# A change to a kernel

A Trainium2 kernel in raw Bass for eight cores. Each change is traced through the code before it is run; then its result is given, and at the end why.

## The inputs

From the reference program:

~~~python
kernel_name = 'mk_prb_d1_jaxref_2048_6bf8cc'
~~~

The reference program's inputs, by name, type and shape, before any split over the cores:

~~~text
L0_attn_x: float32 [4, 4096, 2048]
L0_attn_w_qkv: float32 [6144, 2048]
L0_attn_b_qkv: float32 [6144]
L0_attn_w_out: float32 [2048, 2048]
L0_attn_b_out: float32 [2048]
L0_ffn_gate_w: int32 [8192, 2048]
L0_ffn_gate_scale: float32 [8192]
L0_ffn_up_w: int32 [8192, 2048]
L0_ffn_up_scale: float32 [8192]
L0_ffn_down_w: int32 [2048, 8192]
L0_ffn_down_scale: float32 [2048]
~~~

## The kernel

This version passes the check below.

~~~python
import numpy as np
from contextlib import ExitStack
import concourse.bass as bass
import concourse.mybir as mybir
from concourse.bass_utils import run_bass_kernel_spmd
F32 = mybir.dt.float32
BF16 = mybir.dt.bfloat16
I32 = mybir.dt.int32
AF = mybir.ActivationFunctionType
ALU = mybir.AluOpType
CH = 128
FC = 512
EPS = 1e-5
SBUF0 = 16512
def build_program(D, I, T):
    H = D // CH
    HC = D // 128
    NCH = T // CH
    NIB = I // 128
    NP = H // 2
    NFB = D // 128
    NS2 = NP * NCH
    TH = T // 2
    NG = 2 * NIB
    RING = 8
    LEAD = 6
    SEQ = [(0, t) for t in range(LEAD)]
    for t in range(NCH):
        SEQ += [(1, t)] + ([(0, t + LEAD)] if t + LEAD < NCH else [])
    SEQ += [(p, t) for p in range(2, NP) for t in range(NCH)]
    POS = {pt: n for n, pt in enumerate(SEQ)}
    OWN0, OWNS, LAG = POS[(0, NCH - 1)] + 1, 5, 3
    nc = bass.Bass("TRN2", target_bir_lowering=False)
    def inp(name, shape, dt=F32):
        return nc.dram_tensor(name, shape, dt, kind="ExternalInput").ap()
    xp = inp("xp", [T, D])
    xm = inp("xm", [T, D])
    xmT = inp("xmT", [D, T])
    wkv = inp("wkv", [NP, 128, HC * FC])
    wq = inp("wq", [NP, 128, HC * 256])
    wo = inp("wo", [NFB, 128, HC * 128])
    gw = inp("gw", [NIB, 128, HC * 128], I32)
    uw = inp("uw", [NIB, 128, HC * 128], I32)
    dw = inp("dw", [NFB, 4, 128, NIB // 4 * 128], I32)
    bkv = inp("bkv", [NP, 128, FC])
    bq = inp("bq", [128, H])
    bo = inp("bo", [128, NFB])
    dsc = inp("dsc", [128, NFB])
    gs = inp("gs", [128, NIB])
    us = inp("us", [128, NIB])
    maskc = inp("maskc", [128, 1])
    slope_sq = inp("slope_sq", [1, H])
    posk = inp("posk", [128, 1])
    pospre = inp("pospre", [128, NCH])
    posp1 = inp("posp1", [128, CH])
    diffcT = inp("diffcT", [128, CH])
    causT = inp("causT", [128, CH])
    identf = inp("identf", [128, 128])
    outT = nc.dram_tensor("outT", [D, T], F32, kind="ExternalOutput").ap()
    xb_s = nc.dram_tensor("xb_s", [128, HC * TH], BF16, kind="Internal").ap()
    res_s = nc.dram_tensor("res_s", [D, T], F32, kind="Internal").ap()
    with ExitStack() as ctx:
        def at(name, off, shape, dtype):
            return nc.alloc_sbuf_tensor_at(name, shape, dtype, offset=SBUF0 + off)
        xnO = at("xnO", 0, [128, 2 * HC * TH], BF16)
        xnP = at("xnP", 65536, [128, HC * T], BF16)
        attnT = at("attnT", 65536, [128, H * T], BF16)
        hT = at("hT", 32768, [128, NIB * TH], BF16)
        wkvb = [at(f"wkvb{i}", 131072 + 16384 * i, [128, HC * FC], BF16) for i in range(2)]
        wkvc = at("wkvc", 32768, [128, HC * FC], BF16)
        xt = [at(f"xt{i}", (163840, 172032, 49152, 57344)[i], [128, D], F32) for i in range(4)]
        xnt = [at(f"xnt{i}", 180224 + 4096 * i, [128, D], BF16) for i in range(2)]
        wqb = at("wqb", 163840, [128, HC * 256], BF16)
        qT = at("qT", 172032, [128, 2 * T], BF16)
        dctmp = at("dctmp", 172032, [128, 3 * CH], F32)
        dmask = at("dmask", 180224, [128, H * CH], BF16)
        dqf = at("dqf", 184320, [128, H * CH], BF16)
        S = at("S", 188416, [128, H * CH], F32)
        ring = [at(f"ring{i}", 163840 + 4096 * i, [128, HC * 128], BF16) for i in range(RING)]
        bias = [at(f"bias{i}", 196608 + 2048 * i, [128, FC], F32) for i in range(2)]
        kvs = [at(f"kvs{i}", 200704 + 1024 * i, [128, FC], BF16) for i in range(4)]
        ro = [at(f"ro{i}", 131072 + 8192 * i, [128, T], F32) for i in range(4)]
        rt = [at(f"rt{i}", 196608 + 2048 * i, [128, FC], F32) for i in range(2)]
        xr = [at(f"xr{i}", 200704 + 2048 * i, [128, FC], F32) for i in range(2)]
        onesf = at("onesf", 200704, [1, 128], F32)
        slp = at("slp", 201216, [1, H], F32)
        kd = [at(f"kd{i}", 204800 + 512 * i, [128, 256], BF16) for i in range(2)]
        kT = [at(f"kT{i}", 205824 + 512 * i, [128, 256], BF16) for i in range(2)]
        scT = [at(f"scT{i}", 206848 + 512 * i, [128, 256], BF16) for i in range(2)]
        qd = [at(f"qd{i}", 207872 + 512 * i, [128, 256], BF16) for i in range(2)]
        sg = [at(f"sg{i}", 204800 + 2048 * i, [128, FC], F32) for i in range(2)]
        Sbf = [at(f"Sbf{i}", 208896 + 512 * i, [128, 256], BF16) for i in range(3)]
        c0 = 210432
        wpre = at("wpre", c0, [128, H * NCH], F32)
        gssb = at("gssb", c0, [128, NIB], F32)
        ussb = at("ussb", c0 + 256, [128, NIB], F32)
        identb = at("identb", c0 + 1024, [128, 128], BF16)
        slb = at("slb", c0 + 1280, [128, H], F32)
        nslb = at("nslb", c0 + 1344, [128, H], F32)
        lamc = at("lamc", c0 + 1408, [128, H], F32)
        dkh = at("dkh", c0 + 1472, [128, H], F32)
        bqsb = at("bqsb", c0 + 1536, [128, H], F32)
        bosb = at("bosb", c0 + 1600, [128, NFB], F32)
        dscsb = at("dscsb", c0 + 1664, [128, NFB], F32)
        ppre = at("ppre", c0 + 1728, [128, NCH], F32)
        st6 = [at(f"st6_{i}", c0 + 1792 + 96 * i, [128, 24], F32) for i in range(4)]
        mv = [at(f"mv{i}", c0 + 2176 + 32 * i, [128, 8], F32) for i in range(4)]
        pk = at("pk", c0 + 2304, [128, 1], F32)
        mcol = at("mcol", c0 + 2336, [128, 1], F32)
        epsc = at("epsc", c0 + 2368, [128, 1], F32)
        PS = ctx.enter_context(nc.psum_tensor("PS", [128, 8 * FC], F32))
        def bank(i):
            return PS[:, i * FC:(i + 1) * FC]
        PROJ = (0, 1, 6, 7)
        PT = [bank(2).bitcast(BF16), bank(3).bitcast(BF16)]
        B_TR, B_SC, B_DS, B_AO = bank(2).bitcast(BF16), bank(3), bank(4), bank(5)
        def sem(name):
            return ctx.enter_context(nc.semaphore(name))
        s_slope, s_const, s_const2, s_ident = (
            sem("s_slope"), sem("s_const"), sem("s_const2"), sem("s_ident"))
        s_ones, s_slp, s_slbp, s_slb, s_wpre = (
            sem("s_ones"), sem("s_slp"), sem("s_slbp"), sem("s_slb"), sem("s_wpre"))
        s_x = [sem(f"s_x{i}") for i in range(4)]
        s_dv = sem("s_dv")
        s_var, s_std, s_nmr = sem("s_var"), sem("s_std"), sem("s_nmr")
        s_nrm = sem("s_nrm")
        s_T0, s_T1 = sem("s_T0"), sem("s_T1")
        s_e0, s_e1 = sem("s_e0"), sem("s_e1")
        s_w = [[sem(f"s_w{i}_{k}") for k in range(4)] for i in range(3)]
        s_b = [sem("s_b0"), sem("s_b1")]
        s_kv, s_kve, s_kd, s_sa, s_Si = (
            sem("s_kv"), sem("s_kve"), sem("s_kd"), sem("s_sa"), sem("s_Si"))
        s_dc, s_dcx, s_dm = sem("s_dc"), sem("s_dcx"), sem("s_dm")
        s_gus, s_xsv, s_xb = sem("s_gus"), sem("s_xsv"), sem("s_xb")
        s_wq, s_q, s_qe = sem("s_wq"), sem("s_q"), sem("s_qe")
        s_tr, s_kT, s_dS, s_S, s_cast = (
            sem("s_tr"), sem("s_kT"), sem("s_dS"), sem("s_S"), sem("s_cast"))
        s_scp, s_scT, s_qd, s_at, s_ae = (
            sem("s_scp"), sem("s_scT"), sem("s_qd"), sem("s_at"), sem("s_ae"))
        s_rl = [sem(f"s_rl{i}") for i in range(RING)]
        s_ws = sem("s_ws")
        s_op, s_r = sem("s_op"), sem("s_r")
        s_ro = [sem(f"s_ro{i}") for i in range(4)]
        s_rt = [sem(f"s_rt{i}") for i in range(2)]
        s_rs = [sem(f"s_rs{i}") for i in range(2)]
        s_g, s_u, s_sg, s_h = sem("s_g"), sem("s_u"), sem("s_sg"), sem("s_h")
        s_d, s_rx, s_o = sem("s_d"), sem("s_rx"), sem("s_o")
        block = ctx.enter_context(nc.Block())
        xnPv = xnP[:].rearrange("p (c t) -> p c t", t=T)
        xnOv = [xnO[:, hf * HC * TH:(hf + 1) * HC * TH].rearrange("p (c t) -> p c t", t=TH)
                for hf in range(2)]
        wkvv = [w[:].rearrange("p (c f) -> p c f", f=FC) for w in (*wkvb, wkvc)]
        wqv = wqb[:].rearrange("p (c f) -> p c f", f=256)
        ringv = [r[:].rearrange("p (c f) -> p c f", f=128) for r in ring]
        atv = attnT[:].rearrange("p (h t) -> p h t", t=T)
        hv = hT[:].rearrange("p (b t) -> p b t", t=TH)
        qv = qT[:].rearrange("p (h t) -> p h t", t=T)
        def proj_bank(k):
            return bank((PROJ, (2, 3, 4, 5))[k // 4 % 2][k % 4])
        def two(ap):
            return ap.rearrange("p (h c) -> p h c", c=CH)
        def own_tokens(c, lo, n):
            return xnOv[lo // TH][:, c, lo % TH:lo % TH + n]
        def x_buf(n):
            return (n % 4, n // 4) if n < NCH else (n % 2, NCH // 4 + (n - NCH) // 2)
        def kv_buf(j):
            return (1, 0) if j == 0 else (2, 0) if j == 1 else (j % 2, j // 2 - (j + 1) % 2)
        def pair_chunk(n):
            if n < NS2:
                p, t = SEQ[n]
                return p, t, p
            return n // NCH % NP, n % NCH, n // NCH
        def states(m):
            return m // NCH * (NCH - 1) + min(m % NCH + 1, NCH - 1)
        def kv_done(j):
            return POS[(j, NCH - 1)] + 1 if j < NP else NCH * (j + 1)
        def own_slot(slot):
            i, rest = divmod(slot - OWN0, OWNS)
            return i if rest == 0 and 0 <= i < NCH else None
        @block.sync
        def _(sp):
            def load_x(n):
                src, i = (xp, n) if n < NCH else (xm, n - NCH)
                if 4 <= n < NCH:
                    sp.wait_ge(s_nrm, n - 3)
                elif n >= NCH:
                    sp.wait_ge(s_nrm, n - 3 if n < NCH + 2 else n - 1)
                sp.dma_start(out=xt[x_buf(n)[0]][:], in_=src[i * 128:(i + 1) * 128, :]
                             ).then_inc(s_x[x_buf(n)[0]], 16)
            def load_bias(j):
                if j >= 2:
                    sp.wait_ge(s_kve, kv_done(j - 2))
                sp.dma_start(out=bias[j % 2][:], in_=bkv[j % NP, :, :]).then_inc(s_b[j % 2], 16)
            load_x(0)
            load_x(1)
            sp.wait_ge(s_w[kv_buf(0)[0]][1], 16)
            load_bias(0)
            load_x(2)
            sp.wait_ge(s_w[kv_buf(0)[0]][3], 16)
            load_x(3)
            for o, i in ((mcol[:], maskc), (bqsb[:], bq), (bosb[:], bo), (dscsb[:], dsc)):
                sp.dma_start(out=o, in_=i).then_inc(s_const2, 16)
            load_bias(1)
            for n in range(4, NCH + 2):
                load_x(n)
            load_bias(2)
            load_bias(3)
            for slot in range(OWN0, NS2):
                if slot >= 3 * NCH and slot % NCH == 0:
                    load_bias(slot // NCH + 1)
                i = own_slot(slot)
                if i is not None and i + 2 < NCH:
                    load_x(NCH + i + 2)
            sp.wait_ge(s_nrm, 2 * NCH)
            for k, i in enumerate((diffcT, causT, posp1)):
                sp.dma_start(out=dctmp[:, k * CH:(k + 1) * CH], in_=i).then_inc(s_dc, 16)
            sp.wait_ge(s_e0, 2 * NCH)
            sp.wait_ge(s_e1, 2 * NCH)
            sp.dma_start(out=xb_s, in_=xnO[:, HC * TH:2 * HC * TH]).then_inc(s_xsv, 16)
            sp.wait_ge(s_kd, NS2)
            sp.dma_start(out=gssb[:], in_=gs).then_inc(s_gus, 16)
            sp.dma_start(out=ussb[:], in_=us).then_inc(s_gus, 16)
            for j in range(NP + 1, 2 * NP):
                load_bias(j)
            for fb in range(NFB):
                sp.wait_ge(s_r, 4 * (fb + 1))
                sp.dma_start(out=res_s[fb * 128:(fb + 1) * 128, :], in_=ro[fb % 4][:]
                             ).then_inc(s_ro[fb % 4], 16)
            def down_tile(k):
                hf, fb, tb = k // (2 * NFB), k // 2 % NFB, k % 2
                t0 = hf * TH + tb * FC
                return slice(fb * 128, (fb + 1) * 128), slice(t0, t0 + FC)
            def load_d(k):
                rows, cols = down_tile(k)
                if k >= 2:
                    sp.wait_ge(s_rs[k % 2], 32 * (k // 2))
                sp.dma_start(out=rt[k % 2][:], in_=res_s[rows, cols]).then_inc(s_rt[k % 2], 16)
                sp.dma_start(out=xr[k % 2][:], in_=xmT[rows, cols]).then_inc(s_rt[k % 2], 16)
            for i in range(4):
                sp.wait_ge(s_ro[i], 16 * (NFB // 4))
            load_d(0)
            load_d(1)
            sp.wait_ge(s_u, NG)
            sp.dma_start(out=xnO[:, 0:HC * TH], in_=xb_s).then_inc(s_xb, 16)
            for k in range(4 * NFB):
                rows, cols = down_tile(k)
                for o in (0, FC // 2):
                    sp.wait_ge(s_o, 2 * k + (2 if o else 1))
                    sp.dma_start(out=outT[rows, cols.start + o:cols.start + o + FC // 2],
                                 in_=rt[k % 2][:, o:o + FC // 2]).then_inc(s_rs[k % 2], 16)
                if k + 2 < 4 * NFB:
                    load_d(k + 2)
            for i in range(2):
                sp.wait_ge(s_rs[i], 32 * 2 * NFB)
        @block.gpsimd
        def _(pool):
            def load_kv(j):
                if j >= 3:
                    pool.wait_ge(s_kv, kv_done(0 if j == 3 else j - 2))
                i = kv_buf(j)[0]
                q = HC * FC // 4
                for k in range(4):
                    pool.dma_start(out=(*wkvb, wkvc)[i][:, k * q:(k + 1) * q],
                                   in_=wkv[j % NP, :, k * q:(k + 1) * q]).then_inc(s_w[i][k], 16)
            def load_q(p):
                if p:
                    pool.wait_ge(s_q, 8 * p)
                pool.dma_start(out=wqb[:], in_=wq[p, :, :]).then_inc(s_wq, 16)
            pool.dma_start(out=identb[:], in_=identf).then_inc(s_ident, 16)
            load_kv(0)
            pool.wait_ge(s_x[3], 16)
            load_kv(1)
            pool.wait_ge(s_nrm, NCH // 2)
            for j in range(2, NP):
                load_kv(j)
            pool.wait_ge(s_nrm, 2 * NCH)
            load_q(0)
            load_kv(NP)
            load_kv(NP + 1)
            for p in range(NP - 1):
                load_q(p + 1)
                if NP + p + 2 < 2 * NP:
                    load_kv(NP + p + 2)
            def load(n, src):
                pool.dma_start(out=ring[n % RING][:], in_=src).then_inc(s_rl[n % RING], 16)
            pool.wait_ge(s_q, 8 * NP)
            for n in range(NFB):
                if n == 2:
                    pool.wait_ge(s_at, NS2)
                    pool.wait_ge(s_S, states(NS2 - 1))
                if n >= RING:
                    pool.wait_ge(s_op, 4 * (n - RING + 1))
                load(n, wo[n, :, :])
            for hf in range(2):
                n0 = NFB + hf * (2 * NIB + 4 * NFB)
                for ib in range(NIB):
                    if ib >= RING // 2:
                        pool.wait_ge(s_g, hf * NG + 2 * (ib - RING // 2 + 1))
                    elif hf == 0:
                        pool.wait_ge(s_op, 4 * (NFB - RING + 2 * ib + 1))
                    else:
                        pool.wait_ge(s_d, 8 * NFB - 2 * (RING - 2 * ib - 1))
                    load(n0 + 2 * ib, gw[ib, :, :])
                    if ib >= RING // 2:
                        pool.wait_ge(s_u, hf * NG + 2 * (ib - RING // 2 + 1))
                    elif hf == 0:
                        pool.wait_ge(s_op, 4 * (NFB - RING + 2 * ib + 2))
                    else:
                        pool.wait_ge(s_d, 8 * NFB - 2 * (RING - 2 * ib - 2))
                    load(n0 + 2 * ib + 1, uw[ib, :, :])
                for m in range(4 * NFB):
                    if m >= RING:
                        pool.wait_ge(s_d, hf * 8 * NFB + 2 * (m - RING + 1))
                    else:
                        ib = NIB - RING // 2 + m // 2
                        pool.wait_ge((s_g, s_u)[m % 2], hf * NG + 2 * (ib + 1))
                    load(n0 + 2 * NIB + m, dw[m // 4, m % 4, :, :])
        @block.scalar
        def _(act):
            act.dma_start(out=slp[:], in_=slope_sq).then_inc(s_slope, 16)
            act.dma_start(out=pk[:], in_=posk).then_inc(s_const, 16)
            act.dma_start(out=ppre[:], in_=pospre).then_inc(s_const, 16)
            act.wait_ge(s_slope, 16)
            act.activation(slp[:], slp[:], AF.Sqrt).then_inc(s_slp, 1)
            def decays():
                act.wait_ge(s_const, 32)
                act.wait_ge(s_slb, 1)
                act.activation(lamc[:], slb[:], AF.Exp, scale=-float(CH))
                act.activation(dkh[:], slb[:], AF.Exp, scale=pk[:])
                for h in range(H):
                    act.activation(wpre[:, h * NCH:(h + 1) * NCH], ppre[:], AF.Exp,
                                   scale=slb[:, h:h + 1]).then_inc(s_wpre, 1)
            def deviation(n):
                m = mv[n % 4]
                act.wait_ge(s_var, n + 1)
                act.activation(m[:, 2:3], m[:, 1:2], AF.Sqrt, bias=epsc[:]).then_inc(s_std, 1)
            def normalise(n):
                m = mv[n % 4]
                act.wait_ge(s_nmr, n + 1)
                if n >= 2:
                    act.wait_ge(s_T1, n - 1)
                act.activation(xnt[n % 2][:], xt[x_buf(n)[0]][:], AF.Identity, bias=m[:, 4:5],
                               scale=m[:, 3:4]).then_inc(s_nrm, 1)
            def evict_half(n):
                act.wait_ge(s_T1, n + 1)
                src = PT[1].rearrange("p (c t) -> p c t", t=128)
                if n < NCH:
                    dst = xnPv[:, 8:16, n * 128:(n + 1) * 128]
                else:
                    t0 = (n - NCH) * 128
                    dst = xnOv[t0 // TH][:, 8:16, t0 % TH:t0 % TH + 128]
                act.copy(dst, src).then_inc(s_e1, 1)
            deviation(0)
            normalise(0)
            deviation(1)
            evict_half(0)
            normalise(1)
            decays()
            deviation(2)
            for t in range(NCH):
                if t + 1 < NCH:
                    evict_half(t + 1)
                if t + 2 < NCH:
                    normalise(t + 2)
                if t + 3 < NCH:
                    deviation(t + 3)
            for slot in range(OWN0, NS2):
                i = own_slot(slot)
                if i is not None:
                    deviation(NCH + i)
                    normalise(NCH + i)
                i = own_slot(slot - LAG)
                if i is not None:
                    evict_half(NCH + i)
            act.wait_ge(s_const2, 64)
            act.wait_ge(s_dc, 48)
            act.wait_ge(s_T1, 2 * NCH)
            for h in range(H):
                act.activation(dmask[:, h * CH:(h + 1) * CH], dctmp[:, 0:CH], AF.Exp,
                               scale=nslb[:, h:h + 1])
                act.activation(dqf[:, h * CH:(h + 1) * CH], dctmp[:, 2 * CH:3 * CH], AF.Exp,
                               scale=nslb[:, h:h + 1]).then_inc(s_dcx, 1)
            def attention_out(p, pos):
                c = pos - 3
                if 0 <= c < NCH:
                    m = p * NCH + c
                    act.wait_ge(s_at, m + 1)
                    act.copy(atv[:, 2 * p:2 * p + 2, c * CH:(c + 1) * CH],
                             two(B_AO[:, 0:256])).then_inc(s_ae, 1)
            for p in range(NP):
                for i in range(8):
                    act.wait_ge(s_q, 8 * p + i + 1)
                    if p:
                        act.wait_ge(s_at, NCH * (p - 1) + 4 * (i % 4) + 4)
                    elif i == 0:
                        act.wait_ge(s_dm, 1)
                    act.activation(qv[:, i // 4, (i % 4) * FC:(i % 4 + 1) * FC],
                                   bank(PROJ[i % 4]), AF.Identity,
                                   bias=bqsb[:, 2 * p + i // 4:2 * p + i // 4 + 1]).then_inc(s_qe, 1)
                    if p and i < 3:
                        attention_out(p - 1, NCH + i)
                for t in range(NCH):
                    m = p * NCH + t
                    attention_out(p, t)
                    if t == 0:
                        act.wait_ge(s_Si, p + 1)
                    if m:
                        act.wait_ge(s_S, states(m - 1))
                    if m >= 3:
                        act.wait_ge(s_at, m - 2)
                    act.copy(Sbf[m % 3][:], S[:, p * 256:(p + 1) * 256]).then_inc(s_cast, 1)
            for k in range(4 * NFB):
                fb, tg = k // 4, k % 4
                act.wait_ge(s_op, k + 1)
                if tg == 0 and fb >= 4:
                    act.wait_ge(s_ro[fb % 4], 16 * (fb // 4))
                act.activation(ro[fb % 4][:, tg * FC:(tg + 1) * FC], proj_bank(k), AF.Identity,
                               bias=bosb[:, fb:fb + 1]).then_inc(s_r, 1)
                if k < 3:
                    attention_out(NP - 1, NCH + k)
            act.wait_ge(s_gus, 32)
            for hf in range(2):
                for ib in range(NIB):
                    for tb in range(2):
                        n = hf * NG + 2 * ib + tb
                        act.wait_ge(s_g, n + 1)
                        if n >= 2:
                            act.wait_ge(s_h, n - 1)
                        act.activation(sg[n % 2][:], bank(2 * (ib % 2) + tb), AF.Silu,
                                       scale=gssb[:, ib:ib + 1]).then_inc(s_sg, 1)
        @block.vector
        def _(dve):
            chain = [0]
            def step(ins):
                chain[0] += 1
                ins.then_inc(s_dv, 1)
                dve.wait_ge(s_dv, chain[0])
            dve.memset(onesf[:], 1.0)
            dve.memset(epsc[:], float(EPS)).then_inc(s_ones, 1)
            def slopes():
                dve.wait_ge(s_slbp, 1)
                dve.tensor_copy(slb[:], bank(5)[:, 0:H])
                dve.tensor_scalar(nslb[:], bank(5)[:, 0:H], -1.0, None, ALU.mult).then_inc(s_slb, 1)
            def stats(n):
                dve.wait_ge(s_x[x_buf(n)[0]], 16 * (x_buf(n)[1] + 1))
                if n >= 4:
                    dve.wait_ge(s_nrm, n - 3)
                for k in range(4):
                    ins = dve.bn_stats(st6[n % 4][:, 6 * k:6 * k + 6],
                                       xt[x_buf(n)[0]][:, k * FC:(k + 1) * FC])
                step(ins)
                dve.bn_aggr(mv[n % 4][:, 0:2], st6[n % 4][:]).then_inc(s_var, 1)
            def scale(n):
                m = mv[n % 4]
                dve.wait_ge(s_std, n + 1)
                step(dve.reciprocal(m[:, 3:4], m[:, 2:3]))
                dve.scalar_tensor_tensor(m[:, 4:5], m[:, 0:1], -1.0, m[:, 3:4],
                                         ALU.mult, ALU.mult).then_inc(s_nmr, 1)
            def evict_half(n):
                dve.wait_ge(s_T0, n + 1)
                src = PT[0].rearrange("p (c t) -> p c t", t=128)
                if n < NCH:
                    dst = xnPv[:, 0:8, n * 128:(n + 1) * 128]
                else:
                    t0 = (n - NCH) * 128
                    dst = xnOv[t0 // TH][:, 0:8, t0 % TH:t0 % TH + 128]
                dve.tensor_copy(dst, src).then_inc(s_e0, 1)
            def keys_values(n):
                p, t, j = pair_chunk(n)
                dve.wait_ge(s_kv, n + 1)
                if t == 0:
                    dve.wait_ge(s_b[j % 2], 16 * (j // 2 + 1))
                m = n - NS2
                if m < 0 and n >= 4:
                    dve.wait_ge(s_sa, n - 3)
                elif 0 <= m < 4:
                    dve.wait_ge(s_sa, NS2)
                elif m >= 4:
                    dve.wait_ge(s_at, m - 3)
                ring_bank = PROJ[n % 4]
                dve.tensor_tensor(kvs[n % 4][:], bank(ring_bank), bias[j % 2][:], ALU.add
                                  ).then_inc(s_kve, 1)
                dve.wait_ge(s_kve, n + 1)
                if n == 0:
                    dve.wait_ge(s_wpre, H)
                if m < 0 and n >= 2:
                    dve.wait_ge(s_sa, n - 1)
                elif m >= 2:
                    dve.wait_ge(s_dS, states(m - 2))
                for a in range(2):
                    h = 2 * p + a
                    w = wpre[:, h * NCH + t:h * NCH + t + 1] if m < 0 else dkh[:, h:h + 1]
                    ins = dve.tensor_scalar(kd[n % 2][:, a * CH:(a + 1) * CH],
                                            kvs[n % 4][:, a * CH:(a + 1) * CH], w, None, ALU.mult)
                ins.then_inc(s_kd, 1)
            def state_out(p):
                dve.wait_ge(s_sa, kv_done(p))
                if p == 0:
                    dve.wait_ge(s_const2, 64)
                dve.tensor_scalar(S[:, p * 256:(p + 1) * 256], bank(4 + p % 2)[:, 0:256],
                                  mcol[:], None, ALU.mult).then_inc(s_Si, 1)
            dve.wait_ge(s_ones, 1)
            stats(0)
            slopes()
            scale(0)
            stats(1)
            evict_half(0)
            scale(1)
            stats(2)
            scale(2)
            for slot in range(NS2):
                p, t = SEQ[slot]
                if p == 0 and t + 1 < NCH:
                    evict_half(t + 1)
                i = t + 3 if p == 0 and t + 3 < NCH else None
                if own_slot(slot) is not None:
                    i = NCH + own_slot(slot)
                if i is not None:
                    stats(i)
                if own_slot(slot - LAG) is not None:
                    evict_half(NCH + own_slot(slot - LAG))
                keys_values(slot)
                if i is not None:
                    scale(i)
                if slot and SEQ[slot - 1][1] == NCH - 1:
                    state_out(SEQ[slot - 1][0])
            state_out(NP - 1)
            dve.wait_ge(s_dcx, H)
            dve.tensor_tensor(two(dmask[:]), two(dmask[:]),
                              dctmp[:, CH:2 * CH].unsqueeze(1).broadcast_to([128, H, CH]),
                              ALU.mult).then_inc(s_dm, 1)
            dve.wait_ge(s_dm, 1)
            def attention(p, pos):
                hs = slice(2 * p * CH, (2 * p + 2) * CH)
                c = pos - 1
                if 0 <= c < NCH:
                    m = p * NCH + c
                    dve.wait_ge(s_tr, m + 1)
                    if m >= 2:
                        dve.wait_ge(s_scp, m - 1)
                    dve.tensor_copy(kT[m % 2][:], B_TR[:, 0:256]).then_inc(s_kT, 1)
                    if c < NCH - 1:
                        dve.wait_ge(s_dS, states(m))
                        dve.wait_ge(s_cast, m + 1)
                        if c:
                            dve.wait_ge(s_S, states(m - 1))
                        for a in range(2):
                            sl = S[:, (2 * p + a) * CH:(2 * p + a + 1) * CH]
                            ins = dve.scalar_tensor_tensor(
                                sl, sl, lamc[:, 2 * p + a:2 * p + a + 1],
                                B_DS[:, a * CH:(a + 1) * CH], ALU.mult, ALU.add)
                        ins.then_inc(s_S, 1)
                c = pos - 2
                if 0 <= c < NCH:
                    m = p * NCH + c
                    dve.wait_ge(s_qe, 8 * p + 4 + c // 4 + 1)
                    if m >= 2:
                        dve.wait_ge(s_at, m - 1)
                    dve.tensor_tensor(two(qd[m % 2][:]), qv[:, :, c * CH:(c + 1) * CH],
                                      two(dqf[:, hs]), ALU.mult).then_inc(s_qd, 1)
                    dve.wait_ge(s_scp, m + 1)
                    dve.tensor_tensor(scT[m % 2][:], B_SC[:, 0:256], dmask[:, hs], ALU.mult
                                      ).then_inc(s_scT, 1)
            for p in range(NP):
                if p:
                    for i in range(3):
                        attention(p - 1, NCH + i)
                for t in range(NCH):
                    keys_values(NS2 + p * NCH + t)
                    attention(p, t)
            for i in range(3):
                attention(NP - 1, NCH + i)
            ready = [0]
            def weights_ready(upto):
                while ready[0] < min(upto, 2 * (2 * NIB + 4 * NFB)):
                    n = NFB + ready[0]
                    dve.wait_ge(s_rl[n % RING], 16 * (n // RING + 1))
                    dve.tensor_scalar(ring[n % RING][:], ring[n % RING][:], 128.0, None,
                                      ALU.subtract).then_inc(s_ws, 1)
                    ready[0] += 1
            dve.wait_ge(s_xsv, 16)
            dve.wait_ge(s_gus, 32)
            for hf in range(2):
                k0 = hf * (2 * NIB + 4 * NFB)
                for ib in range(NIB):
                    weights_ready(k0 + 2 * ib + 6)
                    if hf == 0 and ib == 0:
                        for i in range(4):
                            dve.wait_ge(s_ro[i], 16 * (NFB // 4))
                    for tb in range(2):
                        n = hf * NG + 2 * ib + tb
                        dve.wait_ge(s_u, n + 1)
                        dve.wait_ge(s_sg, n + 1)
                        dve.scalar_tensor_tensor(
                            hv[:, ib, tb * FC:(tb + 1) * FC], bank(4 + 2 * (ib % 2) + tb),
                            ussb[:, ib:ib + 1], sg[n % 2][:], ALU.mult, ALU.mult).then_inc(s_h, 1)
                for fb in range(NFB):
                    weights_ready(k0 + 2 * NIB + 4 * fb + 8)
                    for tb in range(2):
                        k = hf * 2 * NFB + 2 * fb + tb
                        dve.wait_ge(s_rt[k % 2], 32 * (k // 2 + 1))
                        dve.tensor_tensor(xr[k % 2][:], rt[k % 2][:], xr[k % 2][:], ALU.add
                                          ).then_inc(s_rx, 1)
                        dve.wait_ge(s_rx, k + 1)
                        last = hf == 1 and fb == NFB - 1
                        dve.wait_ge(s_d, hf * 8 * NFB + 8 * fb + (4 * tb + 4 if last else 6 + tb + 1))
                        for o in (0, FC // 2):
                            dve.scalar_tensor_tensor(
                                rt[k % 2][:, o:o + FC // 2], bank(2 * (fb % 4) + tb)[:, o:o + FC // 2],
                                dscsb[:, fb:fb + 1], xr[k % 2][:, o:o + FC // 2],
                                ALU.mult, ALU.add).then_inc(s_o, 1)
        @block.tensor
        def _(pe):
            pe.wait_ge(s_ones, 1)
            pe.wait_ge(s_slp, 1)
            pe.matmul(bank(5)[:, 0:H], onesf[:], slp[:], start=True, stop=True).then_inc(s_slbp, 1)
            pe.wait_ge(s_ident, 16)
            def transposes(n):
                pe.wait_ge(s_nrm, n + 1)
                if n:
                    pe.wait_ge(s_e0, n)
                for c in range(8):
                    ins = pe.transpose(PT[0][:, c * 128:(c + 1) * 128],
                                       xnt[n % 2][:, c * 128:(c + 1) * 128], identb[:])
                ins.then_inc(s_T0, 1)
                if n:
                    pe.wait_ge(s_e1, n)
                for c in range(8):
                    ins = pe.transpose(PT[1][:, c * 128:(c + 1) * 128],
                                       xnt[n % 2][:, (8 + c) * 128:(9 + c) * 128], identb[:])
                ins.then_inc(s_T1, 1)
            def project(o, n, lhs, tile=None):
                _, t, j = pair_chunk(n)
                buf, use = kv_buf(j)
                for c in range(HC):
                    if t == 0 and c % 4 == 0:
                        pe.wait_ge(s_w[buf][c // 4], 16 * (use + 1))
                    if tile is not None and c == HC // 2:
                        transposes(tile)
                    ins = pe.matmul(o, lhs(c), wkvv[buf][:, c, :],
                                    start=(c == 0), stop=(c == HC - 1))
                ins.then_inc(s_kv, 1)
            def accumulate(n):
                p, t = SEQ[n]
                pe.wait_ge(s_kd, n + 1)
                if t == 0 and p >= 2:
                    pe.wait_ge(s_Si, p - 1)
                for a in range(2):
                    ins = pe.matmul(bank(4 + p % 2)[:, a * CH:(a + 1) * CH],
                                    kd[n % 2][:, a * CH:(a + 1) * CH],
                                    kvs[n % 4][:, (2 + a) * CH:(3 + a) * CH],
                                    start=(t == 0 and a == 0), stop=(t == NCH - 1),
                                    skip_group_check=True)
                ins.then_inc(s_sa, 1)
            transposes(0)
            for slot in range(NS2):
                p, t = SEQ[slot]
                if own_slot(slot - LAG) is not None:
                    transposes(NCH + own_slot(slot - LAG))
                if p == 0:
                    pe.wait_ge(s_e0, t + 1)
                    pe.wait_ge(s_e1, t + 1)
                if slot >= 4:
                    pe.wait_ge(s_kve, slot - 3)
                project(bank(PROJ[slot % 4]), slot,
                        lambda c: xnPv[:, c, t * 128:(t + 1) * 128],
                        t + 1 if p == 0 and t + 1 < NCH else None)
                if slot == 0:
                    pe.wait_ge(s_slb, 1)
                if slot:
                    accumulate(slot - 1)
            accumulate(NS2 - 1)
            pe.wait_ge(s_e0, 2 * NCH)
            pe.wait_ge(s_e1, 2 * NCH)
            def attention(p, pos):
                c = pos - 1
                if 0 <= c < NCH:
                    m = p * NCH + c
                    kv_m = kvs[m % 4]
                    pe.wait_ge(s_kve, NS2 + m + 1)
                    if m:
                        pe.wait_ge(s_kT, m)
                    for a in range(2):
                        ins = pe.transpose(B_TR[:, a * CH:(a + 1) * CH],
                                           kv_m[:, a * CH:(a + 1) * CH], identb[:])
                    ins.then_inc(s_tr, 1)
                    if c < NCH - 1:
                        pe.wait_ge(s_kd, NS2 + m + 1)
                        pe.wait_ge(s_Si, NP)
                        if m:
                            pe.wait_ge(s_S, states(m - 1))
                        for a in range(2):
                            ins = pe.matmul(B_DS[:, a * CH:(a + 1) * CH],
                                            kd[m % 2][:, a * CH:(a + 1) * CH],
                                            kv_m[:, (2 + a) * CH:(3 + a) * CH], start=True, stop=True)
                        ins.then_inc(s_dS, 1)
                c = pos - 2
                if 0 <= c < NCH:
                    m = p * NCH + c
                    pe.wait_ge(s_kT, m + 1)
                    pe.wait_ge(s_qe, 8 * p + 4 + c // 4 + 1)
                    if m:
                        pe.wait_ge(s_scT, m)
                    for a in range(2):
                        ins = pe.matmul(B_SC[:, a * CH:(a + 1) * CH],
                                        kT[m % 2][:, a * CH:(a + 1) * CH],
                                        qv[:, a, c * CH:(c + 1) * CH], start=True, stop=True)
                    ins.then_inc(s_scp, 1)
                c = pos - 3
                if 0 <= c < NCH:
                    m = p * NCH + c
                    pe.wait_ge(s_cast, m + 1)
                    pe.wait_ge(s_qd, m + 1)
                    pe.wait_ge(s_scT, m + 1)
                    if m:
                        pe.wait_ge(s_ae, m)
                    for a in range(2):
                        o = B_AO[:, a * CH:(a + 1) * CH]
                        pe.matmul(o, Sbf[m % 3][:, a * CH:(a + 1) * CH],
                                  qd[m % 2][:, a * CH:(a + 1) * CH], start=True, stop=False)
                        ins = pe.matmul(o, kvs[m % 4][:, (2 + a) * CH:(3 + a) * CH],
                                        scT[m % 2][:, a * CH:(a + 1) * CH], start=False, stop=True)
                    ins.then_inc(s_at, 1)
            for p in range(NP):
                for i in range(8):
                    if i < 4:
                        pe.wait_ge(s_kve, NS2 + NCH * p - 3 + i)
                    else:
                        pe.wait_ge(s_qe, 8 * p + i - 3)
                    if i == 0:
                        pe.wait_ge(s_wq, 16 * (p + 1))
                    a, lo = i // 4, (i % 4) * FC
                    for c in range(HC):
                        ins = pe.matmul(bank(PROJ[i % 4]), wqv[:, c, a * CH:(a + 1) * CH],
                                        own_tokens(c, lo, FC), start=(c == 0), stop=(c == HC - 1))
                    ins.then_inc(s_q, 1)
                    if p and i < 3:
                        attention(p - 1, NCH + i)
                for t in range(NCH):
                    if t < 4:
                        pe.wait_ge(s_qe, 8 * p + 5 + t)
                    else:
                        pe.wait_ge(s_kve, NS2 + NCH * p + t - 3)
                    project(bank(PROJ[t % 4]), NS2 + p * NCH + t,
                            lambda c: own_tokens(c, t * 128, 128))
                    attention(p, t)
            for k in range(4 * NFB):
                fb, tg = k // 4, k % 4
                if tg == 0:
                    pe.wait_ge(s_rl[fb % RING], 16 * (fb // RING + 1))
                if fb == 0:
                    pe.wait_ge(s_kve, 2 * NS2 - 3 + tg)
                    pe.wait_ge(s_ae, NS2 - NCH + 4 * tg + 4)
                elif fb >= 2:
                    pe.wait_ge(s_r, 4 * (fb - 2) + tg + 1)
                for c in range(HC):
                    ins = pe.matmul(proj_bank(k), ringv[fb % RING][:, c, :], atv[:, c, tg * FC:(tg + 1) * FC],
                                    start=(c == 0), stop=(c == HC - 1))
                ins.then_inc(s_op, 1)
                if k < 3:
                    attention(NP - 1, NCH + k)
            for hf in range(2):
                k0 = hf * (2 * NIB + 4 * NFB)
                if hf:
                    pe.wait_ge(s_xb, 16)
                for ib in range(NIB):
                    for up in range(2):
                        n = NFB + k0 + 2 * ib + up
                        pe.wait_ge(s_ws, k0 + 2 * ib + up + 1)
                        for tb in range(2):
                            if ib >= 2:
                                pe.wait_ge((s_sg, s_h)[up], hf * NG + 2 * (ib - 2) + tb + 1)
                            elif hf == 0:
                                pe.wait_ge(s_r, 4 * NFB if up or ib else 4 * NFB - 6 + tb)
                            else:
                                pe.wait_ge(s_o, 2 * (2 * (NFB - 4 + 2 * up + ib) + tb + 1))
                            for c in range(HC):
                                ins = pe.matmul(bank(4 * up + 2 * (ib % 2) + tb),
                                                ringv[n % RING][:, c, :],
                                                xnOv[0][:, c, tb * FC:(tb + 1) * FC],
                                                start=(c == 0), stop=(c == HC - 1))
                            ins.then_inc((s_g, s_u)[up], 1)
                for fb in range(NFB):
                    order = [(q, tb) for q in range(4) for tb in range(2)]
                    if hf == 1 and fb == NFB - 1:
                        order = [(q, tb) for tb in range(2) for q in range(4)]
                    for q, tb in order:
                        n = NFB + k0 + 2 * NIB + 4 * fb + q
                        pe.wait_ge(s_ws, k0 + 2 * NIB + 4 * fb + q + 1)
                        if fb == 0:
                            pe.wait_ge(s_h, hf * NG + 2 * (NIB // 4) * (q + 1))
                        if q == 0 and fb >= 4:
                            pe.wait_ge(s_o, 2 * (hf * 2 * NFB + 2 * (fb - 4) + tb + 1))
                        elif q == 0:
                            pe.wait_ge((s_sg, s_h)[fb // 2],
                                       hf * NG + NG - 4 + 2 * (fb % 2) + tb + 1)
                        for b in range(NIB // 4):
                            ins = pe.matmul(bank(2 * (fb % 4) + tb), ringv[n % RING][:, b, :],
                                            hv[:, q * (NIB // 4) + b, tb * FC:(tb + 1) * FC],
                                            start=(q == 0 and b == 0),
                                            stop=(q == 3 and b == NIB // 4 - 1))
                        ins.then_inc(s_d, 1)
    return nc
_CACHE = {}
def _get_program(D, I, T):
    key = (D, I, T)
    if key not in _CACHE:
        _CACHE[key] = build_program(D, I, T)
    return _CACHE[key]
def make_const_inputs(D, H, T):
    pos = np.arange(CH, dtype=np.float32)
    base = (CH * np.arange(T // CH, dtype=np.float32)).reshape(1, -1)
    return dict(
        slope_sq=np.ldexp(np.ones(H, np.float32), -(np.arange(H) + 1)).reshape(1, H),
        posk=(pos - (CH - 1.0)).reshape(CH, 1).astype(np.float32),
        pospre=(base + pos.reshape(CH, 1) - (T - 1.0)).astype(np.float32),
        posp1=np.tile(pos + 1.0, (128, 1)).astype(np.float32),
        diffcT=np.maximum(pos[None, :] - pos[:, None], 0.0).astype(np.float32),
        causT=(pos[None, :] >= pos[:, None]).astype(np.float32),
        identf=np.eye(128, dtype=np.float32),
    )
def by_partition(v, n):
    return np.ascontiguousarray(np.asarray(v, np.float32).reshape(n, 128).T)
def prep_weights(w_qkv, b_qkv, w_out, b_out, gate_w, gate_scale, up_w, up_scale,
                 down_w, down_scale, D, I):
    H, HC, NIB, NFB = D // CH, D // 128, I // 128, D // 128
    NP = H // 2
    w = w_qkv.reshape(3, NP, 2, CH, HC, 128)
    kv = w[1:3].transpose(1, 5, 4, 0, 2, 3)
    q = w[0].transpose(0, 4, 3, 1, 2)
    bkv = b_qkv.reshape(3, NP, 2 * CH)[1:3].transpose(1, 0, 2).reshape(NP, 1, 4 * CH)
    def blocks(m, dtype):
        m = np.asarray(m).astype(dtype, copy=False)
        o, i = m.shape
        return m.reshape(o // 128, 128, i // 128, 128).transpose(0, 3, 2, 1)
    d = blocks(down_w, np.int32).reshape(NFB, 128, 4, NIB // 4 * 128).transpose(0, 2, 1, 3)
    return dict(
        wkv=np.ascontiguousarray(kv).reshape(NP, 128, HC * FC),
        wq=np.ascontiguousarray(q).reshape(NP, 128, HC * 256),
        wo=np.ascontiguousarray(blocks(w_out, np.float32)).reshape(NFB, 128, HC * 128),
        gw=np.ascontiguousarray(blocks(gate_w, np.int32)).reshape(NIB, 128, HC * 128),
        uw=np.ascontiguousarray(blocks(up_w, np.int32)).reshape(NIB, 128, HC * 128),
        dw=np.ascontiguousarray(d),
        bkv=np.ascontiguousarray(np.broadcast_to(bkv, (NP, 128, FC))),
        bq=by_partition(b_qkv[0:D], H),
        bo=by_partition(b_out, NFB),
        dsc=by_partition(down_scale, NFB),
        gs=by_partition(gate_scale, NIB),
        us=by_partition(up_scale, NIB),
    )
def kernel(L0_attn_x, L0_attn_w_qkv, L0_attn_b_qkv, L0_attn_w_out, L0_attn_b_out,
           L0_ffn_gate_w, L0_ffn_gate_scale, L0_ffn_up_w, L0_ffn_up_scale,
           L0_ffn_down_w, L0_ffn_down_scale):
    x = np.asarray(L0_attn_x, dtype=np.float32)
    B, N, D = x.shape
    H = D // CH
    I = np.asarray(L0_ffn_gate_w).shape[0]
    T = N // 2
    weights = prep_weights(
        np.asarray(L0_attn_w_qkv, np.float32), np.asarray(L0_attn_b_qkv, np.float32),
        np.asarray(L0_attn_w_out, np.float32), np.asarray(L0_attn_b_out, np.float32),
        L0_ffn_gate_w, L0_ffn_gate_scale, L0_ffn_up_w, L0_ffn_up_scale,
        L0_ffn_down_w, L0_ffn_down_scale, D, I)
    nc = _get_program(D, I, T)
    in_maps = []
    for c in range(8):
        b, h = c // 2, c % 2
        d = dict(weights)
        d.update(make_const_inputs(D, H, T))
        d["xm"] = np.ascontiguousarray(x[b, h * T:(h + 1) * T, :])
        d["xmT"] = np.ascontiguousarray(d["xm"].T)
        d["xp"] = np.ascontiguousarray(x[b, 0:T, :]) if h else np.zeros((T, D), np.float32)
        d["maskc"] = np.full((128, 1), 1.0 if h == 1 else 0.0, np.float32)
        in_maps.append(d)
    res = run_bass_kernel_spmd(nc, in_maps, core_ids=list(range(8)))
    outp = np.empty((B, N, D), dtype=np.float32)
    for c in range(8):
        b, h = c // 2, c % 2
        outp[b, h * T:(h + 1) * T, :] = np.asarray(res.results[c]["outT"]).T
    return outp
~~~

## The check

Each version is built for the chip and then run in the instruction-level simulator with its race detector on. The run must end, and the outputs must be finite and agree with the reference within bounds. A version can fail by a data race, a semaphore race, a deadlock, NaN or inf, wrong values, a read of memory that it has not written, or a refusal by the build. The simulator fills memory that was never written with NaN and refuses most reads of bytes that still belong to an earlier tile. The race detector takes semaphore waits and drains, with what follows from them, as order. Queue order serves between TensorE's matmuls and transposes, except in the row-tile case below; on another engine it does not order a compute instruction's write after an earlier compute instruction's read, whatever the distance. It also counts as data races, when nothing orders them, two engines on one PSUM bank and 32-partition quadrant, reads included; two matmuls from different row tiles of one tiling mode into one bank and quadrant; and two Pool instructions in which different Q7 cores both read or both write the same 16 partitions, the cores being counted from each operand's start partition. A wait on an engine's compute instruction covers its earlier compute instructions. Most reads of SBUF or PSUM bytes last written under another tensor's name are refused, padding included.

## Change 1, to the kernel above

~~~diff
--- before.py
+++ after.py
@@ -605,8 +605,11 @@
                         last = hf == 1 and fb == NFB - 1
                         dve.wait_ge(s_d, hf * 8 * NFB + 8 * fb + (4 * tb + 4 if last else 6 + tb + 1))
                         for o in (0, FC // 2):
+                            if last and tb and o:
+                                dve.wait_ge(s_d, 16 * NFB + 4)
                             dve.scalar_tensor_tensor(
-                                rt[k % 2][:, o:o + FC // 2], bank(2 * (fb % 4) + tb)[:, o:o + FC // 2],
+                                rt[k % 2][:, o:o + FC // 2],
+                                bank(0 if last and tb and o else 2 * (fb % 4) + tb)[:, o:o + FC // 2],
                                 dscsb[:, fb:fb + 1], xr[k % 2][:, o:o + FC // 2],
                                 ALU.mult, ALU.add).then_inc(s_o, 1)
         @block.tensor
@@ -781,10 +784,12 @@
                                                 start=(c == 0), stop=(c == HC - 1))
                             ins.then_inc((s_g, s_u)[up], 1)
                 for fb in range(NFB):
-                    order = [(q, tb) for q in range(4) for tb in range(2)]
+                    order = [(q, tb, 0, FC) for q in range(4) for tb in range(2)]
                     if hf == 1 and fb == NFB - 1:
-                        order = [(q, tb) for tb in range(2) for q in range(4)]
-                    for q, tb in order:
+                        order = [(q, tb, o, n) for tb, o, n in ((0, 0, FC), (1, 0, FC // 2),
+                                                                (1, FC // 2, FC // 2))
+                                 for q in range(4)]
+                    for q, tb, o, cols in order:
                         n = NFB + k0 + 2 * NIB + 4 * fb + q
                         pe.wait_ge(s_ws, k0 + 2 * NIB + 4 * fb + q + 1)
                         if fb == 0:
@@ -795,8 +800,10 @@
                             pe.wait_ge((s_sg, s_h)[fb // 2],
                                        hf * NG + NG - 4 + 2 * (fb % 2) + tb + 1)
                         for b in range(NIB // 4):
-                            ins = pe.matmul(bank(2 * (fb % 4) + tb), ringv[n % RING][:, b, :],
-                                            hv[:, q * (NIB // 4) + b, tb * FC:(tb + 1) * FC],
+                            ins = pe.matmul(bank(0 if o else 2 * (fb % 4) + tb)[:, o:o + cols],
+                                            ringv[n % RING][:, b, :],
+                                            hv[:, q * (NIB // 4) + b,
+                                               tb * FC + o:tb * FC + o + cols],
                                             start=(q == 0 and b == 0),
                                             stop=(q == 3 and b == NIB // 4 - 1))
                         ins.then_inc(s_d, 1)
~~~

### Trace

1. The hunks, in order.
 - DVE, down-projection tail: for `last and tb and o` a new `dve.wait_ge(s_d, 16 * NFB + 4)`, and the PSUM operand moves from `bank(2 * (fb % 4) + tb)` to `bank(0)`, columns o to o+256.
 - PE, `order`: entries become (q, tb, o, cols); the last fb of hf=1 gets three groups of four instead of two.
 - PE, matmul: output `bank(0 if o else ...)[:, o:o + cols]`, moving operand `hv[..., tb*FC+o : tb*FC+o+cols]`. `s_d` gains increments.

2. Sizes. `ring` is HC*128 wide and a `dw` block is NIB//4*128 wide, and they are copied to each other. `xnO` spans 65536 bytes, equal to 2*HC*TH*2. With D=2048: HC=16, NFB=16, TH=1024, NIB=64. `hT` takes 64*1024*2=131072 bytes from 32768 to 163840, where `ring` begins, which agrees. So 16*NFB+4=260.

3. `s_d` counts. Half 0 gives 16 fb times 8 = 128. Half 1, fb 0 to 14, gives 120 more, so 248. At fb=15 the order is tb=0 full width (249 to 252), tb=1 columns 0:256 (253 to 256), tb=1 columns 256:512 (257 to 260). DVE's waits: `hf * 8 * NFB + 8 * fb + (4 * tb + 4 ...)` is 128+120+4=252 for tb=0 and 256 for tb=1, and the new wait is 260. Each value is exactly the end of the group it guards. A middle trip, hf=1 fb=7: order is unchanged, o is 0 and cols is 512, and the DVE wait 128+56+7+tb is as before. All increments come from PE alone, whose matmuls the Trainium skill's TensorE page says start and complete in program order, so no other increments can meet these waits.

4. Other waiters on `s_d`. Pool's highest is m=63: 128+2*(63-8+1)=240, reached at the end of fb=14, before the added increments. The hf=1 start waits are at most 8*NFB, reached in half 0. Nothing waits above 260, so the added increments disturb none of them.

5. Names and slices on PE. The comprehension variables tb, o and n stay inside the comprehension; after it `n = NFB + k0 + ...` is assigned as before. For o=256: hv columns 512+256 to 512+512=1024, the end of the TH=1024 row. Output is `bank(0)[:, 256:512]`, 256 fp32 within one 2 KiB bank. Moving width 256 and output width 256 match. hv was written by DVE before; PE waited `s_h` for all of them at fb=0 of this half. The operands are of the same kinds and memories as before.

6. Who used bank 0 last? fb=12, tb=0 writes bank 2*(12%4)+0=0, and DVE reads it at k=32+24=56 in two halves, raising `s_o` to 113 and 114. The question: does PE wait for those reads before the third group writes bank 0? Its `s_o` wait at q=0, tb=1 is `2 * (hf * 2 * NFB + 2 * (fb - 4) + tb + 1)` = 2*(32+22+2)=112, which covers k=55 only. By that line alone the reads of bank 0 at k=56 are uncovered.

7. Other order towards PE: `pe.wait_ge(s_ws, k0 + 2 * NIB + 4 * fb + q + 1)`. With k0=192 and fb=15 this is 381+q. `s_ws` is raised only by DVE in `weights_ready`. At DVE's fb=13 the target is 192+128+52+8=380; at fb=14 it is 384. So increments 381 to 384 are issued at the start of DVE's fb=14 trip, after the `scalar_tensor_tensor` instructions of fb=12 and fb=13 on the same engine. A wait on an engine's compute instruction covers its earlier compute instructions, so PE at 381 has all reads of k up to 59 behind it, bank 0 at k=56 included. Could 381 be reached earlier through the `ib` calls? Their largest is 192+126+6=324, and `ready` only advances. The suspicion of step 6 closes here.

8. Bank conflicts while fb=15 runs. DVE may be reading banks 4 and 5 (fb=14), bank 6 (k=62) and bank 7 columns 0:256 (k=63, o=0). The third group writes bank 0 only. DVE waits 256 before it touches bank 7, after PE's last bank 7 write, and 260 before bank 0, after PE's last write of all. The Trainium skill's PSUM page makes a collision a matter of bank and quadrant, so moving the second half to bank 0 keeps PE away from the bank being drained. ACT's last PSUM reads are the Silu ones on banks 0 to 3, which PE waited out through `s_sg` at fb=0 and fb=1.

9. Accumulation flags. The group in bank 7 starts at q=0, b=0 and clears bits for that bank; the one in bank 0 starts likewise and clears bits in bank 0. The PSUM page says a start clears the whole 2 KiB bank over the quadrants written, so two groups open at once in one bank, each with its own start, would be harmful. Here the groups run one after another in different banks, and bank 0's fb=12 data has been drained. Inside a group, b=1 to 15 and q=1 to 3 accumulate onto bits set by b=0 over the same columns.

10. Ring life. The third group rereads ring slots of n for q=0 to 3 of fb=15. No load follows m=63 of half 1, so nothing overwrites them, and no DVE rescale follows 384.

11. Hang check. DVE at k=63, o=256 waits 260; PE's third group needs `s_ws` up to 384 and `s_o` 112, both supplied earlier on DVE's queue than that wait. SP's store of the o=256 half waits `s_o` 2*63+2=128, still given by the same instruction, and `s_o` increments per tile stay at two. The first half can be stored while PE computes the second; it reads `rt[1][:, 0:256]`, and DVE then writes columns 256:512, disjoint. No cycle.

12. Weighing. Values are the same sums over the same 64 blocks, split by column, and the DVE reads pair bank 0 columns 256:512 with xr and rt columns 256:512. The riskiest new access is PE's write of bank 0 against DVE's read at fb=12; the `s_ws` wait of 381 closes it through DVE's queue position. The forecast is that the version passes.

Verdict before the run: it passes the check (chance of passing: 94 in 100).

### Result

The version passed the check. It also gave the right result on a Trainium2 chip.

## Why change 1 passed

A near version failed with a data race:

~~~text
PsumBankConflict: PSUM bank conflict (core 0): DVE READ(PS) and the earlier PE WRITE(PS) both use PSUM bank 7, partitions 0-31, and nothing orders them: the earlier instruction is PE instruction #20486 and engine DVE is only synchronized with PE instructions through #20465.
Prior Instruction I-33279 :  PE Matmult out=[dt.float32@PS_set+3840:[[4096, 128], [1, 256]]] in=[dt.bfloat16@hT_46_set+21248:[[65536, 128], [1, 256]], dt.bfloat16@ring5_67_set+512:[[2048, 128], [1, 128]]] start_tensor_calc=False stop_tensor_calc=False tile_size=(128, 128) tile_position=(0, 0) 
[cut]
~~~

From that version to this one:

~~~diff
--- before.py
+++ after.py
@@ -609,5 +609,6 @@
                                 dve.wait_ge(s_d, 16 * NFB + 4)
                             dve.scalar_tensor_tensor(
-                                rt[k % 2][:, o:o + FC // 2], bank(2 * (fb % 4) + tb)[:, o:o + FC // 2],
+                                rt[k % 2][:, o:o + FC // 2],
+                                bank(0 if last and tb and o else 2 * (fb % 4) + tb)[:, o:o + FC // 2],
                                 dscsb[:, fb:fb + 1], xr[k % 2][:, o:o + FC // 2],
                                 ALU.mult, ALU.add).then_inc(s_o, 1)
@@ -800,11 +801,10 @@
                                        hf * NG + NG - 4 + 2 * (fb % 2) + tb + 1)
                         for b in range(NIB // 4):
-                            ins = pe.matmul(bank(2 * (fb % 4) + tb)[:, o:o + cols],
+                            ins = pe.matmul(bank(0 if o else 2 * (fb % 4) + tb)[:, o:o + cols],
                                             ringv[n % RING][:, b, :],
                                             hv[:, q * (NIB // 4) + b,
                                                tb * FC + o:tb * FC + o + cols],
-                                            start=(q == 0 and b == 0 and o == 0),
-                                            stop=(q == 3 and b == NIB // 4 - 1),
-                                            skip_group_check=(cols < FC))
+                                            start=(q == 0 and b == 0),
+                                            stop=(q == 3 and b == NIB // 4 - 1))
                         ins.then_inc(s_d, 1)
     return nc
~~~

The change splits the last output tile (hf=1, fb=15, tb=1) into two column halves, so that DVE drains columns 0:256 after `s_d` reaches 256 while PE still accumulates columns 256:512. The easiest place to break is there: DVE reading one half of a PSUM bank while PE writes the other half. The check counts two engines on one bank and quadrant as a race, disjoint columns included, and the Trainium skill's PSUM page reports the same collision on silicon.

`bank(0 if o else 2 * (fb % 4) + tb)[:, o:o + cols]` keeps them apart: the second half goes to bank 0, and DVE reads it there only after `dve.wait_ge(s_d, 16 * NFB + 4)`, that is 260. The near version had that wait but kept the second half in bank 7. Its message shows PE writing `PS_set+3840`, which is 7*512+256, the second half in bank 7, against a DVE read of bank 7 with nothing ordering them; the reader is the o=0 `scalar_tensor_tensor`, since DVE is ordered only through #20465, the last matmul before the second half's group, and #20486 is that group's 21st (q=1, b=4).

Reusing bank 0 is safe because `pe.wait_ge(s_ws, k0 + 2 * NIB + 4 * fb + q + 1)`, 381 at q=0, stands behind DVE's fb=12 reads. The second group can also use an ordinary `start=(q == 0 and b == 0)`.

The trace in hindsight. The forecast was right. Step 8 decided it, on the bank split, with steps 6 and 7 closing the reuse of bank 0. Step 4 is false in one place: 240 is reached at the end of fb=13 (128 + 14 * 8), not of fb=14, which ends at 248. Its conclusion stands, since both counts come before the added increments. The result settles the doubt of step 6 about `s_o` 112 leaving k=56 uncovered: the `s_ws` wait orders those reads. No step rested on left-out lines.

To carry over. When a change lets one engine drain part of a PSUM tile while TensorE still fills the rest, check that the two parts lie in different banks or quadrants, and that the last reader of a borrowed bank is ordered before the new group's first write.
